# A change to a kernel

A Trainium2 kernel in raw Bass. Each change is traced through the code before it is run; then its result is given, and at the end why.

## The inputs

From the reference program:

~~~python
kernel_name = 'mk_macaron_d1_jaxref_r8_368061'
_drawn_inputs = setup_inputs
def setup_inputs(seed: int=0):
    np.random.seed(seed)
    _w = jnp.asarray
    def _L0_attn_setup():
        import jax, jax.numpy as jnp
        import numpy as np
        B, T, D = (8, 512, 128)
        def log_g(x):
            return jnp.where(x >= 0, jnp.log(jnp.maximum(x, 0) + 0.5), -jax.nn.softplus(-x))
        key = jax.random.key(seed)
        kx, kf, ki, kh = jax.random.split(key, 4)
        s = 1.0 / np.sqrt(D).astype(np.float32)
        return {'x': jax.random.normal(kx, (B, T, D), dtype=jnp.float32), 'Wf': jax.random.normal(kf, (D, D), dtype=jnp.float32) * s, 'Wi': jax.random.normal(ki, (D, D), dtype=jnp.float32) * s, 'Wh': jax.random.normal(kh, (D, D), dtype=jnp.float32) * s}
    _L0_attn_in = _L0_attn_setup()
    def _L0_ffn_setup():
        import jax, jax.numpy as jnp
        import numpy as np
        EPS = 1e-08
        def _ternary_linear(x, w):
            alpha = jnp.mean(jnp.abs(w))
            w_t = jnp.sign(w) * (jnp.abs(w) > 0.5 * alpha).astype(w.dtype)
            w_q = w + jax.lax.stop_gradient(w_t - w)
            d = x.shape[-1]
            rms = jnp.sqrt(jnp.sum(x * x, axis=-1, keepdims=True)) / jnp.sqrt(jnp.asarray(d, x.dtype))
            x_norm = x / (rms + EPS)
            return jnp.einsum('bsd,fd->bsf', x_norm, w_q)
        key = jax.random.key(seed)
        k1, k2, k3 = jax.random.split(key, 3)
        d_model, d_ff = (128, 512)
        B, S = (4, 512)
        x = jax.random.normal(k1, (B, S, d_model), dtype=jnp.float32)
        w_up = jax.random.normal(k2, (d_ff, d_model), dtype=jnp.float32) * 0.02
        w_down = jax.random.normal(k3, (d_model, d_ff), dtype=jnp.float32) * 0.02
        return {'x': x, 'w_up': w_up, 'w_down': w_down}
    _L0_ffn_in = _L0_ffn_setup()
    _d = {'L0_attn_x': _L0_attn_in['x'], 'L0_attn_Wf': _L0_attn_in['Wf'], 'L0_attn_Wi': _L0_attn_in['Wi'], 'L0_attn_Wh': _L0_attn_in['Wh'], 'L0_ffn_w_up': _L0_ffn_in['w_up'], 'L0_ffn_w_down': _L0_ffn_in['w_down']}
    _x0 = _d['L0_attn_x']
    _d['L0_attn_x'] = jax.random.normal(jax.random.fold_in(jax.random.key(seed), 1), (32, 256, 128), dtype=_x0.dtype)
    del _x0
    return _d
def setup_inputs(seed=0):
    import zlib
    import numpy as np
    out = dict(_drawn_inputs(seed))
    spreads = {}
    factors = {}
    for name, (base, spread) in spreads.items():
        noise = np.random.default_rng([zlib.crc32(name.encode()), seed]).standard_normal(out[name].shape)
        drawn = base * np.exp(spread * noise) if base else spread * noise
        out[name] = jnp.asarray(drawn.astype(out[name].dtype))
    for name, factor in factors.items():
        out[name] = (out[name] * factor).astype(out[name].dtype)
    return out
~~~

## The kernel

This version passes the check below.

~~~python
from contextlib import ExitStack
import concourse.bass as bass
from concourse import mybir
F32 = mybir.dt.float32
F16 = mybir.dt.float16
BF16 = mybir.dt.bfloat16
ALU = mybir.AluOpType
ACT = mybir.ActivationFunctionType
AXIS = mybir.AxisListType
P = 128
TILES = 4
GT = TILES * P
LN_EPS = 1e-5
RMS_EPS = 1e-8
H_SPLIT = 256.0
XN_SPLIT = 4096.0
POOL_TILES = 2
HALF = P // 2
OFF_DIAGONAL = -float(2 ** 60)
def build_macaron(nc, x_in, w_f, w_i, w_h, w_up, w_down, x_out):
    batch, seq, d = x_in.shape
    dff = w_up.shape[0]
    chunks = dff // P
    tiles = batch * seq // P
    groups = tiles // TILES
    assert d == P and chunks == 4 and GT % seq == 0 and groups % 2 == 0
    x_src = x_in.rearrange("b s d -> (b s) d").rearrange("(n p) d -> p n d", p=P)
    x_dst = x_out.rearrange("b s d -> (b s) d").rearrange("(n p) d -> p n d", p=P)
    with ExitStack() as ctx:
        def sb(name, shape, dt=F32):
            return ctx.enter_context(nc.sbuf_tensor(name, shape, dt))
        def sem(name):
            return ctx.enter_context(nc.semaphore(name))
        X = sb("X", [P, tiles, d])
        ident = sb("ident", [P, P])
        ident16 = sb("ident16", [P, P], BF16)
        off_diag = sb("off_diag", [P, TILES, HALF], BF16)
        ones = sb("ones", [P, P])
        half = sb("half", [P, 4 * TILES])
        minus_half = sb("minus_half", [P, TILES])
        up_raw = sb("up_raw", [P, chunks, d])
        down_raw = sb("down_raw", [P, dff])
        gate_raw = sb("gate_raw", [P, 3, d])
        below = sb("below", [P, dff])
        up_t = sb("up_t", [P, dff])
        down_t = sb("down_t", [P, dff])
        abs_sum = sb("abs_sum", [P, 2])
        limit = sb("limit", [P, 4])
        up_w = sb("up_w", [P, dff], F16)
        down_w = sb("down_w", [P, chunks, d], F16)
        gate_w = sb("gate_w", [P, 3, d])
        st = sb("st", [P, 3, 2, TILES, 6])
        mv = [sb(f"mv{l}", [P, tiles, 2]) for l in range(3)]
        neg_mean = [sb(f"neg_mean{l}", [P, tiles]) for l in range(3)]
        shift = sb("shift", [P, tiles])
        rstd = [sb(f"rstd{l}", [P, tiles]) for l in range(3)]
        var_eps = [sb(f"var_eps{l}", [P, 2, 4 * TILES]) for l in range(3)]
        root = [sb(f"root{l}", [P, 2, 4 * TILES]) for l in range(3)]
        den = [sb(f"den{l}", [P, 2, 2 * TILES]) for l in range(3)]
        xn = sb("xn", [P, 2, TILES, d])
        xt_hi = sb("xt_hi", [P, 2, GT], F16)
        xt_lo = sb("xt_lo", [P, 2, GT], F16)
        h_hi = sb("h_hi", [P, 2, chunks, GT], F16)
        h_lo = sb("h_lo", [P, 2, chunks, GT], F16)
        h_half = sb("h_half", [P, 2, chunks, GT], F16)
        square_junk = sb("square_junk", [P, 2, TILES, P], BF16)
        ssq = sb("ssq", [P, 2, TILES])
        rms = sb("rms", [P, 2, TILES])
        rms_den = sb("rms_den", [P, 2, TILES])
        y_scale = sb("y_scale", [P, 2, TILES])
        xt = sb("xt", [P, 2, GT])
        sig_h = sb("sig_h", [P, 2, GT])
        sig_i = sb("sig_i", [P, 2, GT])
        cand = sb("cand", [P, 2, GT])
        inject = sb("inject", [P, 2, GT])
        hidden = sb("hidden", [P, 2, GT])
        T = ctx.enter_context(nc.psum_tensor("T", [P, GT], F32))
        G = ctx.enter_context(nc.psum_tensor("G", [P, TILES, P], F32))
        U01 = ctx.enter_context(nc.psum_tensor("U01", [P, 2, GT], F32))
        U23 = ctx.enter_context(nc.psum_tensor("U23", [P, 2, GT], F32))
        Y = ctx.enter_context(nc.psum_tensor("Y", [P, 2, TILES, d], F32))
        U = [U01, U23]
        Z = [[U01[:, 0, :], U01[:, 1, :], U23[:, 0, :]],
             [U23[:, 1, :], Y[:, 0].rearrange("p t d -> p (t d)"), Y[:, 1].rearrange("p t d -> p (t d)")]]
        O = G
        x_loaded = [sem(f"x_loaded{g}") for g in range(groups)]
        x_stored = sem("x_stored")
        w_up_loaded, w_down_loaded, w_gate_loaded = sem("w_up_loaded"), sem("w_down_loaded"), sem("w_gate_loaded")
        consts_set, ident_zero = sem("consts_set"), sem("ident_zero")
        wsum_done, wtotal_done, limit_done = sem("wsum_done"), sem("wtotal_done"), sem("limit_done")
        mask_done = sem("mask_done")
        below_done, ternary_done = sem("below_done"), sem("ternary_done")
        w_turned, w_taken = sem("w_turned"), sem("w_taken")
        stats_done = [sem(f"stats_done{l}") for l in range(3)]
        mv_done = [sem(f"mv_done{l}") for l in range(3)]
        var_set = [sem(f"var_set{l}") for l in range(3)]
        root_done = [sem(f"root_done{l}") for l in range(3)]
        den_done = [sem(f"den_done{l}") for l in range(3)]
        rstd_done = [sem(f"rstd_done{l}") for l in range(3)]
        shift_done, xn_act_ready = sem("shift_done"), sem("xn_act_ready")
        xn_ready, xt_ready, xt_taken, hi_ready = sem("xn_ready"), sem("xt_ready"), sem("xt_taken"), sem("hi_ready")
        up_ready, gelu_done = sem("up_ready"), sem("gelu_done")
        h_hi_done, h_lo_done, h_half_done = sem("h_hi_done"), sem("h_lo_done"), sem("h_half_done")
        gram_done, ssq_done, rms_ready = sem("gram_done"), sem("ssq_done"), sem("rms_ready")
        rms_den_done, y_scale_done = sem("rms_den_done"), sem("y_scale_done")
        down_done, ffn_added = sem("down_done"), sem("ffn_added")
        gate_ready, sig_done, cand_done = sem("gate_ready"), sem("sig_done"), sem("cand_done")
        inject_done, scan_done = sem("inject_done"), sem("scan_done")
        turned_back, rnn_added = sem("turned_back"), sem("rnn_added")
        block = ctx.enter_context(nc.Block())
        def cols(g, n=TILES):
            return slice(g * TILES, g * TILES + n)
        def links(l):
            return [(l, g, 1) for g in range(groups if l == 1 else 4)] + \
                   [(l, g, 2) for g in range(groups if l == 1 else 4, groups, 2)]
        def link_of(l, g):
            return next(i for i, (_, first, n) in enumerate(links(l)) if first <= g < first + n)
        def by_both(n):
            return groups + 2 <= n < 2 * groups
        def of_ffn(F):
            return F % groups
        @block.sync
        def _(sp):
            for g in range(groups):
                if g == 2:
                    sp.wait_ge(w_up_loaded, 16)
                    sp.wait_ge(w_down_loaded, 16)
                sp.dma_start(X[:, cols(g), :], x_src[:, cols(g), :]).then_inc(x_loaded[g], 16)
            for g in range(groups):
                sp.wait_ge(ffn_added, groups + g + 1)
                sp.dma_start(x_dst[:, cols(g), :], X[:, cols(g), :]).then_inc(x_stored, 16)
            sp.wait_ge(x_stored, 16 * groups)
        @block.gpsimd
        def _(pool):
            eng = nc.gpsimd
            eng.memset(ident[:], 0.0).then_inc(ident_zero, 1)
            eng.memset(ones[:], 1.0).then_inc(consts_set, 1)
            eng.memset(half[:], 0.5).then_inc(consts_set, 1)
            eng.memset(minus_half[:], -0.5).then_inc(consts_set, 1)
            pool.wait_ge(ident_zero, 1)
            eng.affine_select(out=ident[:], in_=ident[:], compare_op=ALU.not_equal, fill=1.0, base=0,
                              pattern=[[-1, P]], channel_multiplier=1).then_inc(consts_set, 1)
            def gram_constants():
                eng.memset(ident16[:], 0.0).then_inc(ident_zero, 1)
                eng.memset(off_diag[:], OFF_DIAGONAL).then_inc(ident_zero, 1)
                pool.wait_ge(ident_zero, 3)
                eng.affine_select(out=ident16[:], in_=ident16[:], compare_op=ALU.not_equal, fill=1.0, base=0,
                                  pattern=[[-1, P]], channel_multiplier=1).then_inc(consts_set, 1)
                for n in range(2):
                    eng.affine_select(out=off_diag[:], in_=off_diag[:], compare_op=ALU.not_equal, fill=0.0, base=-n * HALF,
                                      pattern=[[0, TILES], [-1, HALF]], channel_multiplier=1).then_inc(mask_done, 1)
                    pool.wait_ge(mask_done, n + 1)
            def ln_roots(i, l, first, n):
                w, par, s = n * TILES, i % 2, XN_SPLIT ** -2
                var = mv[l][:, cols(first, w), 1]
                pool.wait_ge(mv_done[l], i + 1)
                eng.tensor_scalar(var_eps[l][:, par, 0:w], var, s * RMS_EPS ** 2, LN_EPS * s * RMS_EPS ** 2,
                                  ALU.mult, ALU.add).then_inc(var_set[l], 1)
                eng.tensor_scalar(var_eps[l][:, par, w:2 * w], var, s, 1.0, ALU.mult, ALU.mult).then_inc(var_set[l], 1)
                eng.tensor_scalar(neg_mean[l][:, cols(first, w)], mv[l][:, cols(first, w), 0], -1.0, 1.0,
                                  ALU.mult, ALU.mult).then_inc(var_set[l], 1)
                pool.wait_ge(var_set[l], 3 * (i + 1))
                eng.tensor_tensor(root[l][:, par, 0:2 * w], var_eps[l][:, par, 0:2 * w], half[:, 0:2 * w],
                                  ALU.pow).then_inc(root_done[l], 1)
                pool.wait_ge(root_done[l], i + 1)
                eng.tensor_tensor(den[l][:, par, 0:w], root[l][:, par, 0:w], root[l][:, par, w:2 * w],
                                  ALU.add).then_inc(den_done[l], 1)
            def rnn_scales(g):
                pool.wait_ge(var_set[1], 2 * (g + 1))
                eng.tensor_tensor(rstd[1][:, cols(g)], var_eps[1][:, g % 2, 0:TILES], minus_half[:],
                                  ALU.pow).then_inc(rstd_done[1], 1)
                pool.wait_ge(rstd_done[1], g + 1)
                eng.tensor_tensor(shift[:, cols(g)], neg_mean[1][:, cols(g)], rstd[1][:, cols(g)],
                                  ALU.mult).then_inc(shift_done, 1)
            def norm(n):
                l, g = divmod(n, groups)
                pool.wait_ge(rstd_done[l], link_of(l, g) + 1)
                if n >= 2:
                    pool.wait_ge(xt_ready, n - 1)
                for t in range(POOL_TILES if by_both(n) else TILES):
                    c = g * TILES + t
                    m = eng.tensor_scalar(xn[:, n % 2, t, :], X[:, c, :], neg_mean[l][:, c:c + 1], rstd[l][:, c:c + 1],
                                          ALU.add, ALU.mult)
                m.then_inc(xn_ready, 1)
            def rms_step(F):
                par = F % 2
                pool.wait_ge(ssq_done, F + 1)
                eng.tensor_tensor(rms[:, par, :], ssq[:, par, :], half[:, 0:TILES], ALU.pow).then_inc(rms_ready, 1)
                pool.wait_ge(rms_ready, F + 1)
                eng.tensor_scalar(rms_den[:, par, :], rms[:, par, :], 2.0 * (2.0 / dff) ** 0.5, 2.0 * H_SPLIT * RMS_EPS,
                                  ALU.mult, ALU.add).then_inc(rms_den_done, 1)
            def inject_step(g):
                pool.wait_ge(cand_done, g + 1)
                pool.wait_ge(sig_done, 3 * g + 2)
                if g >= 2:
                    pool.wait_ge(scan_done, g - 1)
                eng.tensor_tensor(inject[:, g % 2, :], sig_i[:, g % 2, :], cand[:, g % 2, :], ALU.mult).then_inc(inject_done, 1)
            gram_constants()
            ln_roots(0, *links(0)[0])
            norm(0)
            ln_roots(1, *links(0)[1])
            norm(1)
            ln_roots(2, *links(0)[2])
            for s in range(0, 3 * groups):
                k, r, q = s, s - groups, s - 2 * groups
                if s + 2 < 3 * groups:
                    norm(s + 2)
                if 0 <= r < groups:
                    inject_step(r)
                if 0 <= s - 13 < groups:
                    rnn_scales(s - 13)
                if k == 0:
                    ln_roots(3, *links(0)[3])
                if k + 4 < groups and k % 2 == 1:
                    ln_roots(link_of(0, k + 3), *links(0)[link_of(0, k + 3)])
                if 0 <= s - 28 < groups and (s < 32 or s % 2 == 0):
                    ln_roots(link_of(2, s - 28), *links(2)[link_of(2, s - 28)])
                if 0 <= k - 1 < groups:
                    rms_step(k - 1)
                if 0 <= q - 1 < groups:
                    rms_step(q - 1 + groups)
            rms_step(2 * groups - 1)
        @block.scalar
        def _(act):
            eng = nc.scalar
            eng.dma_start(up_raw[:], w_up.rearrange("(c p) d -> p c d", p=P)).then_inc(w_up_loaded, 16)
            eng.dma_start(down_raw[:], w_down).then_inc(w_down_loaded, 16)
            for n, w in enumerate((w_h, w_i, w_f)):
                eng.dma_start(gate_raw[:, n, :], w).then_inc(w_gate_loaded, 16)
            act.preload_act_table(ACT.Gelu)
            def high_part(F):
                n = F if F < groups else F + groups
                act.wait_ge(xt_ready, n + 1)
                if F >= 2:
                    act.wait_ge(up_ready, 2 * F - 2)
                eng.copy(xt_hi[:, F % 2, :], T[:]).then_inc(hi_ready, 1)
            def rnn_moments(g):
                act.wait_ge(mv_done[1], g + 1)
                if g >= 2:
                    act.wait_ge(rstd_done[1], g - 1)
                eng.activation(var_eps[1][:, g % 2, 0:TILES], mv[1][:, cols(g), 1], ACT.Copy, bias=LN_EPS).then_inc(var_set[1], 1)
                eng.mul(neg_mean[1][:, cols(g)], mv[1][:, cols(g), 0], -1.0).then_inc(var_set[1], 1)
            def norm_rest(n):
                g = n - groups
                act.wait_ge(shift_done, g + 1)
                act.wait_ge(xt_ready, n - 1)
                for t in range(POOL_TILES, TILES):
                    c = g * TILES + t
                    m = eng.activation(xn[:, n % 2, t, :], X[:, c, :], ACT.Identity, bias=shift[:, c:c + 1],
                                       scale=rstd[1][:, c:c + 1])
                m.then_inc(xn_act_ready, 1)
            def gelu(F, part):
                act.wait_ge(up_ready, 2 * F + part + 1)
                eng.activation(U[part][:], U[part][:], ACT.Gelu, scale=1.0 / XN_SPLIT).then_inc(gelu_done, 1)
            def h_high(F, part):
                act.wait_ge(gelu_done, 2 * F + part + 1)
                if F >= 2:
                    act.wait_ge(down_done, F - 1)
                eng.mul(h_hi[:, F % 2, 2 * part:2 * part + 2, :], U[part][:], H_SPLIT).then_inc(h_hi_done, 1)
            def copy_turned(g):
                act.wait_ge(xt_ready, groups + g + 1)
                if g >= 2:
                    act.wait_ge(gate_ready, 3 * (g - 1))
                eng.copy(xt[:, g % 2, :], T[:]).then_inc(xt_taken, 1)
            def gate(g, n):
                act.wait_ge(gate_ready, 3 * g + n + 1)
                if n == 1 and g >= 2:
                    act.wait_ge(inject_done, g - 1)
                out = (sig_h[:, g % 2, :], sig_i[:, g % 2, :], Z[g % 2][2])[n]
                eng.activation(out, Z[g % 2][n], ACT.Sigmoid).then_inc(sig_done, 1)
            def turned(n):
                if groups <= n < 2 * groups:
                    copy_turned(n - groups)
                elif n < 3 * groups:
                    high_part(n if n < groups else n - groups)
            def sum_squares(F):
                act.wait_ge(gram_done, F + 1)
                if F >= 2:
                    act.wait_ge(rms_ready, F - 1)
                for t in range(TILES):
                    m = eng.activation(square_junk[:, F % 2, t, 0:HALF], G[:, t, 0:HALF], ACT.Relu, accum_out=ssq[:, F % 2, t:t + 1])
                m.then_inc(ssq_done, 1)
            def ffn(F, n_next):
                gelu(F, 0)
                turned(n_next)
                h_high(F, 0)
                gelu(F, 1)
                h_high(F, 1)
                if F not in (0, groups):
                    sum_squares(F - 1)
            act.wait_ge(w_turned, 1)
            eng.copy(up_w[:], Y[:, 0].rearrange("p t d -> p (t d)")).then_inc(w_taken, 1)
            high_part(0)
            act.wait_ge(w_turned, 2)
            eng.copy(gate_w[:], G[:, 0:3, :]).then_inc(w_taken, 1)
            for k in range(groups):
                if k == 1:
                    act.wait_ge(w_turned, 3)
                    eng.copy(down_w[:], Y[:, 1]).then_inc(w_taken, 1)
                ffn(k, k + 1)
                if k >= 12:
                    rnn_moments(k - 12)
            act.preload_act_table(ACT.Sigmoid)
            for r in range(groups):
                if r + 1 < groups:
                    turned(groups + r + 1)
                for n in range(3):
                    gate(r, n)
                if r == 0:
                    sum_squares(groups - 1)
                if by_both(groups + r + 2):
                    norm_rest(groups + r + 2)
                if r + 4 < groups:
                    rnn_moments(r + 4)
            act.preload_act_table(ACT.Gelu)
            turned(2 * groups)
            for k in range(groups):
                ffn(groups + k, 2 * groups + k + 1)
            sum_squares(2 * groups - 1)
        @block.tensor
        def _(pe):
            pe.wait_ge(consts_set, 4)
            pe.wait_ge(wsum_done, 2)
            pe.matmul(G[:, 0, 0:2], ones[:], abs_sum[:], start=True, stop=True).then_inc(wtotal_done, 1)
            pe.wait_ge(ternary_done, 1)
            for c in range(chunks):
                m = pe.transpose(Y[:, 0, c, :], up_t[:, c * P:(c + 1) * P], ident[:])
            m.then_inc(w_turned, 1)
            def turn(n):
                pe.wait_ge(xn_ready, n + 1)
                if by_both(n):
                    pe.wait_ge(xn_act_ready, n - groups - 1)
                if n >= 1:
                    pe.wait_ge(xt_taken, n)
                for t in range(TILES):
                    m = pe.transpose(T[:, t * P:(t + 1) * P], xn[:, n % 2, t, :], ident[:])
                m.then_inc(xt_ready, 1)
            def up(F, part):
                n = F if F < groups else F + groups
                if part == 0:
                    pe.wait_ge(xt_taken, n + 1)
                if F == 0:
                    pe.wait_ge(w_taken, 1)
                elif F == groups:
                    pe.wait_ge(sig_done, 3 * groups - 4 + 2 * part)
                    pe.wait_ge(cand_done, groups - 1 + part)
                    pe.wait_ge(scan_done, groups - 1)
                else:
                    pe.wait_ge(h_lo_done, 2 * F + part - 1)
                for c in range(2):
                    f0 = (2 * part + c) * P
                    pe.matmul(U[part][:, c, :], up_w[:, f0:f0 + P], xt_hi[:, F % 2, :], start=True, stop=False)
                    m = pe.matmul(U[part][:, c, :], up_w[:, f0:f0 + P], xt_lo[:, F % 2, :], start=False, stop=True)
                m.then_inc(up_ready, 1)
            def gram(F):
                par = F % 2
                pe.wait_ge(h_lo_done, 2 * F + 2)
                pe.wait_ge(h_half_done, 2 * F + 2)
                if F == 0:
                    pe.wait_ge(consts_set, 5)
                    pe.wait_ge(mask_done, 2)
                    pe.wait_ge(w_taken, 2)
                elif F == groups:
                    pe.wait_ge(rnn_added, groups)
                if F >= 1:
                    pe.wait_ge(ssq_done, F)
                for n in range(2):
                    pe.matmul(G[n * HALF:(n + 1) * HALF, :, 0:HALF], ident16[:, n * HALF:(n + 1) * HALF], off_diag[:],
                              start=True, stop=False, tile_position=(0, n * HALF))
                for t in range(TILES):
                    for c in range(chunks):
                        last = t == TILES - 1 and c == chunks - 1
                        for part in (h_half, h_lo):
                            for n in range(2):
                                i = slice(t * P + n * HALF, t * P + (n + 1) * HALF)
                                m = pe.matmul(G[n * HALF:(n + 1) * HALF, t, 0:HALF], h_hi[:, par, c, i], part[:, par, c, i],
                                              start=False, stop=last and part is h_lo, tile_position=(0, n * HALF))
                m.then_inc(gram_done, 1)
            def down(F):
                par = F % 2
                if F == 0:
                    pe.wait_ge(w_taken, 3)
                if F >= 2:
                    pe.wait_ge(ffn_added, F - 1)
                for t in range(TILES):
                    for c in range(chunks):
                        for part in (h_hi, h_lo):
                            m = pe.matmul(Y[:, par, t, :], part[:, par, c, t * P:(t + 1) * P], down_w[:, c, :],
                                          start=(c == 0 and part is h_hi), stop=(c == chunks - 1 and part is h_lo))
                m.then_inc(down_done, 1)
            def gates(g):
                pe.wait_ge(xt_taken, groups + g + 1)
                if g >= 2:
                    pe.wait_ge(cand_done, g - 1)
                    pe.wait_ge(sig_done, 3 * (g - 1))
                    pe.wait_ge(scan_done, g - 1)
                elif g == 0:
                    pe.wait_ge(h_lo_done, 2 * groups)
                for n in range(3):
                    if g == 1 and n >= 1:
                        pe.wait_ge(ffn_added, groups - 2 + n)
                    pe.matmul(Z[g % 2][n], gate_w[:, n, :], xt[:, g % 2, :], start=True, stop=True).then_inc(gate_ready, 1)
            def turn_back(g):
                pe.wait_ge(scan_done, g + 1)
                if g == 0:
                    pe.wait_ge(ssq_done, groups)
                else:
                    pe.wait_ge(rnn_added, g)
                for t in range(TILES):
                    m = pe.transpose(O[:, t, :], hidden[:, g % 2, t * P:(t + 1) * P], ident[:])
                m.then_inc(turned_back, 1)
            turn(0)
            pe.wait_ge(w_gate_loaded, 48)
            pe.wait_ge(limit_done, 1)
            for n in range(3):
                m = pe.transpose(G[:, n, :], gate_raw[:, n, :], ident[:])
            m.then_inc(w_turned, 1)
            up(0, 0)
            turn(1)
            up(0, 1)
            pe.wait_ge(ternary_done, 2)
            for c in range(chunks):
                m = pe.transpose(Y[:, 1, c, :], down_t[:, c * P:(c + 1) * P], ident[:])
            m.then_inc(w_turned, 1)
            for k in range(1, groups):
                up(k, 0)
                turn(k + 1)
                up(k, 1)
                gram(k - 1)
                down(k - 1)
            for r in range(groups):
                turn(groups + r + 1)
                gates(r)
                if r >= 1:
                    turn_back(r - 1)
                if r == 0:
                    gram(groups - 1)
                    down(groups - 1)
            up(groups, 0)
            turn(2 * groups + 1)
            up(groups, 1)
            turn_back(groups - 1)
            for k in range(1, groups):
                up(groups + k, 0)
                if k + 1 < groups:
                    turn(2 * groups + k + 1)
                up(groups + k, 1)
                gram(groups + k - 1)
                down(groups + k - 1)
            gram(2 * groups - 1)
            down(2 * groups - 1)
        @block.vector
        def _(dve):
            vec = nc.vector
            def weight_sum(n):
                dve.wait_ge((w_up_loaded, w_down_loaded)[n], 16)
                vec.tensor_reduce(abs_sum[:, n:n + 1], down_raw[:] if n else up_raw[:].rearrange("p c d -> p (c d)"),
                                  AXIS.X, ALU.add, apply_absolute_value=True).then_inc(wsum_done, 1)
            def weight_limits():
                dve.wait_ge(wtotal_done, 1)
                for n in range(2):
                    for sign in range(2):
                        m = vec.tensor_scalar(limit[:, 2 * n + sign:2 * n + sign + 1], G[:, 0, n:n + 1],
                                              (0.5 if sign == 0 else -0.5) / (dff * d), None, ALU.mult)
                m.then_inc(limit_done, 1)
                dve.wait_ge(limit_done, 1)
            def ternary_below(n, raw):
                if n:
                    dve.wait_ge(ternary_done, n)
                vec.tensor_scalar(below[:], raw, limit[:, 2 * n + 1:2 * n + 2], None, ALU.is_lt).then_inc(below_done, 1)
            def ternary(n, raw, out):
                dve.wait_ge(below_done, n + 1)
                vec.scalar_tensor_tensor(out=out[:], in0=raw, scalar=limit[:, 2 * n:2 * n + 1], in1=below[:],
                                         op0=ALU.is_gt, op1=ALU.subtract).then_inc(ternary_done, 1)
            def stats(l, g):
                if l == 0:
                    dve.wait_ge(x_loaded[g], 16)
                elif l == 1:
                    dve.wait_ge(ffn_added, g + 1)
                else:
                    dve.wait_ge(rnn_added, g + 1)
                for t in range(TILES):
                    m = vec.bn_stats(st[:, l, g % 2, t, :], X[:, g * TILES + t, :])
                m.then_inc(stats_done[l], 1)
            def mean_var(l, g):
                dve.wait_ge(stats_done[l], g + 1)
                for t in range(TILES):
                    m = vec.bn_aggr(mv[l][:, g * TILES + t, :], st[:, l, g % 2, t, :])
                _, first, n = links(l)[link_of(l, g)]
                if g == first + n - 1:
                    m.then_inc(mv_done[l], 1)
            def scales(i, l, first, n):
                dve.wait_ge(den_done[l], i + 1)
                vec.reciprocal(rstd[l][:, cols(first, n * TILES)], den[l][:, i % 2, 0:n * TILES]).then_inc(rstd_done[l], 1)
            def low_part(F):
                dve.wait_ge(hi_ready, F + 1)
                vec.tensor_tensor(xt_lo[:, F % 2, :], T[:], xt_hi[:, F % 2, :], ALU.subtract).then_inc(xt_taken, 1)
            def h_low(F, part):
                dve.wait_ge(h_hi_done, 2 * F + part + 1)
                vec.scalar_tensor_tensor(out=h_lo[:, F % 2, 2 * part:2 * part + 2, :], in0=U[part][:], scalar=H_SPLIT,
                                         in1=h_hi[:, F % 2, 2 * part:2 * part + 2, :],
                                         op0=ALU.mult, op1=ALU.subtract).then_inc(h_lo_done, 1)
            def h_halves(F, part):
                dve.wait_ge(h_hi_done, 2 * F + part + 1)
                if F >= 2:
                    dve.wait_ge(gram_done, F - 1)
                vec.tensor_scalar(h_half[:, F % 2, 2 * part:2 * part + 2, :], h_hi[:, F % 2, 2 * part:2 * part + 2, :],
                                  0.5, None, ALU.mult).then_inc(h_half_done, 1)
            def scale_y(F):
                dve.wait_ge(rms_den_done, F + 1)
                vec.reciprocal(y_scale[:, F % 2, :], rms_den[:, F % 2, :]).then_inc(y_scale_done, 1)
            def add_ffn(F):
                dve.wait_ge(y_scale_done, F + 1)
                dve.wait_ge(down_done, F + 1)
                for t in range(TILES):
                    xt_ = X[:, of_ffn(F) * TILES + t, :]
                    m = vec.scalar_tensor_tensor(out=xt_, in0=Y[:, F % 2, t, :], scalar=y_scale[:, F % 2, t:t + 1], in1=xt_,
                                                 op0=ALU.mult, op1=ALU.add)
                m.then_inc(ffn_added, 1)
            def candidate(g):
                dve.wait_ge(sig_done, 3 * g + 1)
                if g >= 2:
                    dve.wait_ge(inject_done, g - 1)
                vec.scalar_tensor_tensor(out=cand[:, g % 2, :], in0=Z[g % 2][0], scalar=0.5, in1=sig_h[:, g % 2, :],
                                         op0=ALU.add, op1=ALU.max).then_inc(cand_done, 1)
            def scan(g):
                dve.wait_ge(inject_done, g + 1)
                dve.wait_ge(sig_done, 3 * g + 3)
                if g >= 2:
                    dve.wait_ge(turned_back, g - 1)
                for b in range(GT // seq):
                    part = slice(b * seq, (b + 1) * seq)
                    m = vec.tensor_tensor_scan(hidden[:, g % 2, part], Z[g % 2][2][:, part], inject[:, g % 2, part],
                                               0.5, ALU.mult, ALU.add)
                m.then_inc(scan_done, 1)
            def add_rnn(g):
                dve.wait_ge(turned_back, g + 1)
                vec.tensor_tensor(X[:, cols(g), :], O[:], X[:, cols(g), :], ALU.add).then_inc(rnn_added, 1)
            def finish_ffn(k, q):
                for j, E in ((k - 2, k - 2), (q - 2, groups + q - 2)):
                    if 0 <= j < groups:
                        scale_y(E)
                        add_ffn(E)
            stats(0, 0)
            mean_var(0, 0)
            weight_sum(0)
            weight_sum(1)
            weight_limits()
            ternary_below(0, up_raw[:].rearrange("p c d -> p (c d)"))
            scales(0, *links(0)[0])
            ternary(0, up_raw[:].rearrange("p c d -> p (c d)"), up_t)
            stats(0, 1)
            mean_var(0, 1)
            stats(0, 2)
            mean_var(0, 2)
            low_part(0)
            scales(1, *links(0)[1])
            ternary_below(1, down_raw[:])
            ternary(1, down_raw[:], down_t)
            stats(0, 3)
            mean_var(0, 3)
            scales(2, *links(0)[2])
            for s in range(0, 3 * groups + 2):
                k, r, q = s, s - groups, s - 2 * groups
                F = k if k < groups else groups + q
                in_ffn = 0 <= k < groups or 0 <= q < groups
                if k + 4 < groups:
                    stats(0, k + 4)
                    mean_var(0, k + 4)
                if 0 <= r - 1 < groups:
                    scan(r - 1)
                if not in_ffn:
                    finish_ffn(k, q)
                if 0 <= r < groups:
                    candidate(r)
                if 0 <= s - 24 < groups:
                    stats(2, s - 24)
                    mean_var(2, s - 24)
                if in_ffn:
                    if F + 1 not in (groups, 2 * groups):
                        low_part(F + 1)
                    finish_ffn(k, q)
                    h_low(F, 0)
                    h_halves(F, 0)
                if in_ffn:
                    h_low(F, 1)
                    h_halves(F, 1)
                if 0 <= s - 11 < groups:
                    stats(1, s - 11)
                    mean_var(1, s - 11)
                if 0 <= r - 1 < groups:
                    add_rnn(r - 1)
                if r == groups - 1:
                    low_part(groups)
                if k == 0:
                    scales(3, *links(0)[3])
                if k + 4 < groups and k % 2 == 1:
                    scales(link_of(0, k + 3), *links(0)[link_of(0, k + 3)])
                if 0 <= s - 28 < groups and (s < 32 or s % 2 == 0):
                    scales(link_of(2, s - 28), *links(2)[link_of(2, s - 28)])
def kernel(**inputs):
    import numpy as np
    import concourse.bacc as bacc
    from concourse.bass_utils import run_bass_kernel_spmd as run
    names = ["L0_attn_x", "L0_attn_Wf", "L0_attn_Wi", "L0_attn_Wh", "L0_ffn_w_up", "L0_ffn_w_down"]
    nc = bacc.Bacc("TRN2", target_bir_lowering=False, num_devices=1)
    arrays, args = {}, []
    for name in names:
        a = np.ascontiguousarray(inputs[name])
        arrays[f"in_{name}"] = a
        args.append(nc.dram_tensor(f"in_{name}", a.shape, mybir.dt.from_np(a.dtype), kind="ExternalInput").ap())
    out = nc.dram_tensor("out_x", arrays["in_L0_attn_x"].shape, F32, kind="ExternalOutput").ap()
    build_macaron(nc, *args, out)
    return run(nc, [arrays], core_ids=[0]).results[0]["out_x"]
~~~

## The check

Each version is built for the chip and then run in the instruction-level simulator with its race detector on. The run must end, and the outputs must be finite and agree with the reference within bounds. A version can fail by a data race, a semaphore race, a deadlock, NaN or inf, wrong values, a read of memory that it has not written, or a refusal by the build. The simulator fills memory that was never written with NaN and refuses most reads of bytes that still belong to an earlier tile. The race detector takes semaphore waits and drains, with what follows from them, as order. Queue order serves between TensorE's matmuls and transposes, except in the row-tile case below; on another engine it does not order a compute instruction's write after an earlier compute instruction's read, whatever the distance. It also counts as data races, when nothing orders them, two engines on one PSUM bank and 32-partition quadrant, reads included; two matmuls from different row tiles of one tiling mode into one bank and quadrant; and two Pool instructions in which different Q7 cores both read or both write the same 16 partitions, the cores being counted from each operand's start partition. A wait on an engine's compute instruction covers its earlier compute instructions. Most reads of SBUF or PSUM bytes last written under another tensor's name are refused, padding included.

## Change 1, to the kernel above

~~~diff
--- before.py
+++ after.py
@@ -50,12 +50,12 @@
         down_w = sb("down_w", [P, chunks, d], F16)
         gate_w = sb("gate_w", [P, 3, d])
         st = sb("st", [P, 3, 2, TILES, 6])
-        mv = [sb(f"mv{l}", [P, tiles, 2]) for l in range(3)]
+        mv = [sb(f"mv{l}", [P, tiles, 3]) for l in range(3)]
         neg_mean = [sb(f"neg_mean{l}", [P, tiles]) for l in range(3)]
         shift = sb("shift", [P, tiles])
         rstd = [sb(f"rstd{l}", [P, tiles]) for l in range(3)]
-        var_eps = [sb(f"var_eps{l}", [P, 2, 4 * TILES]) for l in range(3)]
-        root = [sb(f"root{l}", [P, 2, 4 * TILES]) for l in range(3)]
+        var_eps = sb("var_eps", [P, 2, TILES])
+        root = [sb(f"root{l}", [P, 2, 2 * TILES, 2]) for l in range(3)]
         den = [sb(f"den{l}", [P, 2, 2 * TILES]) for l in range(3)]
         xn = sb("xn", [P, 2, TILES, d])
         xt_hi = sb("xt_hi", [P, 2, GT], F16)
@@ -66,7 +66,7 @@
         square_junk = sb("square_junk", [P, 2, TILES, P], BF16)
         ssq = sb("ssq", [P, 2, TILES])
         rms = sb("rms", [P, 2, TILES])
-        rms_den = sb("rms_den", [P, 2, TILES])
+        rms_den = sb("rms_den", [P, 4, TILES])
         y_scale = sb("y_scale", [P, 2, TILES])
         xt = sb("xt", [P, 2, GT])
         sig_h = sb("sig_h", [P, 2, GT])
@@ -111,8 +111,8 @@
         def cols(g, n=TILES):
             return slice(g * TILES, g * TILES + n)
         def links(l):
-            return [(l, g, 1) for g in range(groups if l == 1 else 4)] + \
-                   [(l, g, 2) for g in range(groups if l == 1 else 4, groups, 2)]
+            singles = 4 if l == 0 else groups
+            return [(l, g, 1) for g in range(singles)] + [(l, g, 2) for g in range(singles, groups, 2)]
         def link_of(l, g):
             return next(i for i, (_, first, n) in enumerate(links(l)) if first <= g < first + n)
         def by_both(n):
@@ -151,23 +151,21 @@
                                       pattern=[[0, TILES], [-1, HALF]], channel_multiplier=1).then_inc(mask_done, 1)
                     pool.wait_ge(mask_done, n + 1)
             def ln_roots(i, l, first, n):
-                w, par, s = n * TILES, i % 2, XN_SPLIT ** -2
-                var = mv[l][:, cols(first, w), 1]
+                w, par = n * TILES, i % 2
                 pool.wait_ge(mv_done[l], i + 1)
-                eng.tensor_scalar(var_eps[l][:, par, 0:w], var, s * RMS_EPS ** 2, LN_EPS * s * RMS_EPS ** 2,
+                eng.tensor_scalar(mv[l][:, cols(first, w), 2], mv[l][:, cols(first, w), 1], RMS_EPS ** 2, LN_EPS * RMS_EPS ** 2,
                                   ALU.mult, ALU.add).then_inc(var_set[l], 1)
-                eng.tensor_scalar(var_eps[l][:, par, w:2 * w], var, s, 1.0, ALU.mult, ALU.mult).then_inc(var_set[l], 1)
                 eng.tensor_scalar(neg_mean[l][:, cols(first, w)], mv[l][:, cols(first, w), 0], -1.0, 1.0,
                                   ALU.mult, ALU.mult).then_inc(var_set[l], 1)
-                pool.wait_ge(var_set[l], 3 * (i + 1))
-                eng.tensor_tensor(root[l][:, par, 0:2 * w], var_eps[l][:, par, 0:2 * w], half[:, 0:2 * w],
+                pool.wait_ge(var_set[l], 2 * (i + 1))
+                eng.tensor_tensor(root[l][:, par, 0:w, :], mv[l][:, cols(first, w), 1:3], half[:, 0:2 * w].rearrange("p (t e) -> p t e", e=2),
                                   ALU.pow).then_inc(root_done[l], 1)
                 pool.wait_ge(root_done[l], i + 1)
-                eng.tensor_tensor(den[l][:, par, 0:w], root[l][:, par, 0:w], root[l][:, par, w:2 * w],
+                eng.tensor_tensor(den[l][:, par, 0:w], root[l][:, par, 0:w, 0], root[l][:, par, 0:w, 1],
                                   ALU.add).then_inc(den_done[l], 1)
             def rnn_scales(g):
                 pool.wait_ge(var_set[1], 2 * (g + 1))
-                eng.tensor_tensor(rstd[1][:, cols(g)], var_eps[1][:, g % 2, 0:TILES], minus_half[:],
+                eng.tensor_tensor(rstd[1][:, cols(g)], var_eps[:, g % 2, :], minus_half[:],
                                   ALU.pow).then_inc(rstd_done[1], 1)
                 pool.wait_ge(rstd_done[1], g + 1)
                 eng.tensor_tensor(shift[:, cols(g)], neg_mean[1][:, cols(g)], rstd[1][:, cols(g)],
@@ -187,7 +185,7 @@
                 pool.wait_ge(ssq_done, F + 1)
                 eng.tensor_tensor(rms[:, par, :], ssq[:, par, :], half[:, 0:TILES], ALU.pow).then_inc(rms_ready, 1)
                 pool.wait_ge(rms_ready, F + 1)
-                eng.tensor_scalar(rms_den[:, par, :], rms[:, par, :], 2.0 * (2.0 / dff) ** 0.5, 2.0 * H_SPLIT * RMS_EPS,
+                eng.tensor_scalar(rms_den[:, F % 4, :], rms[:, par, :], 2.0 * ((1.0 if F < groups else 2.0) / dff) ** 0.5, 2.0 * H_SPLIT * RMS_EPS,
                                   ALU.mult, ALU.add).then_inc(rms_den_done, 1)
             def inject_step(g):
                 pool.wait_ge(cand_done, g + 1)
@@ -203,6 +201,10 @@
             ln_roots(2, *links(0)[2])
             for s in range(0, 3 * groups):
                 k, r, q = s, s - groups, s - 2 * groups
+                if 0 <= k - 2 < groups:
+                    rms_step(k - 2)
+                if 0 <= q - 2 < groups:
+                    rms_step(q - 2 + groups)
                 if s + 2 < 3 * groups:
                     norm(s + 2)
                 if 0 <= r < groups:
@@ -213,12 +215,9 @@
                     ln_roots(3, *links(0)[3])
                 if k + 4 < groups and k % 2 == 1:
                     ln_roots(link_of(0, k + 3), *links(0)[link_of(0, k + 3)])
-                if 0 <= s - 28 < groups and (s < 32 or s % 2 == 0):
+                if 0 <= s - 28 < groups:
                     ln_roots(link_of(2, s - 28), *links(2)[link_of(2, s - 28)])
-                if 0 <= k - 1 < groups:
-                    rms_step(k - 1)
-                if 0 <= q - 1 < groups:
-                    rms_step(q - 1 + groups)
+            rms_step(2 * groups - 2)
             rms_step(2 * groups - 1)
         @block.scalar
         def _(act):
@@ -233,22 +232,20 @@
                 act.wait_ge(xt_ready, n + 1)
                 if F >= 2:
                     act.wait_ge(up_ready, 2 * F - 2)
-                eng.copy(xt_hi[:, F % 2, :], T[:]).then_inc(hi_ready, 1)
+                eng.mul(xt_hi[:, F % 2, :], T[:], XN_SPLIT).then_inc(hi_ready, 1)
             def rnn_moments(g):
                 act.wait_ge(mv_done[1], g + 1)
                 if g >= 2:
                     act.wait_ge(rstd_done[1], g - 1)
-                eng.activation(var_eps[1][:, g % 2, 0:TILES], mv[1][:, cols(g), 1], ACT.Copy, bias=LN_EPS).then_inc(var_set[1], 1)
+                eng.activation(var_eps[:, g % 2, :], mv[1][:, cols(g), 1], ACT.Copy, bias=LN_EPS).then_inc(var_set[1], 1)
                 eng.mul(neg_mean[1][:, cols(g)], mv[1][:, cols(g), 0], -1.0).then_inc(var_set[1], 1)
-            def norm_rest(n):
+            def norm_tile(n, t):
                 g = n - groups
                 act.wait_ge(shift_done, g + 1)
                 act.wait_ge(xt_ready, n - 1)
-                for t in range(POOL_TILES, TILES):
-                    c = g * TILES + t
-                    m = eng.activation(xn[:, n % 2, t, :], X[:, c, :], ACT.Identity, bias=shift[:, c:c + 1],
-                                       scale=rstd[1][:, c:c + 1])
-                m.then_inc(xn_act_ready, 1)
+                c = g * TILES + t
+                eng.activation(xn[:, n % 2, t, :], X[:, c, :], ACT.Identity, bias=shift[:, c:c + 1],
+                               scale=rstd[1][:, c:c + 1]).then_inc(xn_act_ready, 1)
             def gelu(F, part):
                 act.wait_ge(up_ready, 2 * F + part + 1)
                 eng.activation(U[part][:], U[part][:], ACT.Gelu, scale=1.0 / XN_SPLIT).then_inc(gelu_done, 1)
@@ -302,18 +299,19 @@
                     rnn_moments(k - 12)
             act.preload_act_table(ACT.Sigmoid)
             for r in range(groups):
-                if r + 1 < groups:
-                    turned(groups + r + 1)
-                for n in range(3):
-                    gate(r, n)
+                turned(groups + r + 1)
+                gate(r, 0)
+                if by_both(groups + r + 2):
+                    norm_tile(groups + r + 2, 2)
+                gate(r, 1)
+                if by_both(groups + r + 2):
+                    norm_tile(groups + r + 2, 3)
+                gate(r, 2)
                 if r == 0:
                     sum_squares(groups - 1)
-                if by_both(groups + r + 2):
-                    norm_rest(groups + r + 2)
                 if r + 4 < groups:
                     rnn_moments(r + 4)
             act.preload_act_table(ACT.Gelu)
-            turned(2 * groups)
             for k in range(groups):
                 ffn(groups + k, 2 * groups + k + 1)
             sum_squares(2 * groups - 1)
@@ -329,7 +327,7 @@
             def turn(n):
                 pe.wait_ge(xn_ready, n + 1)
                 if by_both(n):
-                    pe.wait_ge(xn_act_ready, n - groups - 1)
+                    pe.wait_ge(xn_act_ready, 2 * (n - groups - 1))
                 if n >= 1:
                     pe.wait_ge(xt_taken, n)
                 for t in range(TILES):
@@ -344,7 +342,8 @@
                 elif F == groups:
                     pe.wait_ge(sig_done, 3 * groups - 4 + 2 * part)
                     pe.wait_ge(cand_done, groups - 1 + part)
-                    pe.wait_ge(scan_done, groups - 1)
+                    if part == 1:
+                        pe.wait_ge(scan_done, groups - 1)
                 else:
                     pe.wait_ge(h_lo_done, 2 * F + part - 1)
                 for c in range(2):
@@ -355,7 +354,8 @@
             def gram(F):
                 par = F % 2
                 pe.wait_ge(h_lo_done, 2 * F + 2)
-                pe.wait_ge(h_half_done, 2 * F + 2)
+                if F >= groups:
+                    pe.wait_ge(h_half_done, 2 * (F - groups) + 2)
                 if F == 0:
                     pe.wait_ge(consts_set, 5)
                     pe.wait_ge(mask_done, 2)
@@ -370,11 +370,11 @@
                 for t in range(TILES):
                     for c in range(chunks):
                         last = t == TILES - 1 and c == chunks - 1
-                        for part in (h_half, h_lo):
+                        for left, right in ((h_hi, h_hi), (h_hi, h_lo), (h_lo, h_hi)) if F < groups else ((h_hi, h_half), (h_hi, h_lo)):
                             for n in range(2):
                                 i = slice(t * P + n * HALF, t * P + (n + 1) * HALF)
-                                m = pe.matmul(G[n * HALF:(n + 1) * HALF, t, 0:HALF], h_hi[:, par, c, i], part[:, par, c, i],
-                                              start=False, stop=last and part is h_lo, tile_position=(0, n * HALF))
+                                m = pe.matmul(G[n * HALF:(n + 1) * HALF, t, 0:HALF], left[:, par, c, i], right[:, par, c, i],
+                                              start=False, stop=last and (left is h_lo if F < groups else right is h_lo), tile_position=(0, n * HALF))
                 m.then_inc(gram_done, 1)
             def down(F):
                 par = F % 2
@@ -473,19 +473,14 @@
                 vec.scalar_tensor_tensor(out=out[:], in0=raw, scalar=limit[:, 2 * n:2 * n + 1], in1=below[:],
                                          op0=ALU.is_gt, op1=ALU.subtract).then_inc(ternary_done, 1)
             def stats(l, g):
-                if l == 0:
-                    dve.wait_ge(x_loaded[g], 16)
-                elif l == 1:
-                    dve.wait_ge(ffn_added, g + 1)
-                else:
-                    dve.wait_ge(rnn_added, g + 1)
+                dve.wait_ge(x_loaded[g], 16)
                 for t in range(TILES):
                     m = vec.bn_stats(st[:, l, g % 2, t, :], X[:, g * TILES + t, :])
                 m.then_inc(stats_done[l], 1)
             def mean_var(l, g):
                 dve.wait_ge(stats_done[l], g + 1)
                 for t in range(TILES):
-                    m = vec.bn_aggr(mv[l][:, g * TILES + t, :], st[:, l, g % 2, t, :])
+                    m = vec.bn_aggr(mv[l][:, g * TILES + t, 0:2], st[:, l, g % 2, t, :])
                 _, first, n = links(l)[link_of(l, g)]
                 if g == first + n - 1:
                     m.then_inc(mv_done[l], 1)
@@ -494,21 +489,24 @@
                 vec.reciprocal(rstd[l][:, cols(first, n * TILES)], den[l][:, i % 2, 0:n * TILES]).then_inc(rstd_done[l], 1)
             def low_part(F):
                 dve.wait_ge(hi_ready, F + 1)
-                vec.tensor_tensor(xt_lo[:, F % 2, :], T[:], xt_hi[:, F % 2, :], ALU.subtract).then_inc(xt_taken, 1)
+                vec.scalar_tensor_tensor(out=xt_lo[:, F % 2, :], in0=T[:], scalar=XN_SPLIT, in1=xt_hi[:, F % 2, :],
+                                         op0=ALU.mult, op1=ALU.subtract).then_inc(xt_taken, 1)
             def h_low(F, part):
                 dve.wait_ge(h_hi_done, 2 * F + part + 1)
                 vec.scalar_tensor_tensor(out=h_lo[:, F % 2, 2 * part:2 * part + 2, :], in0=U[part][:], scalar=H_SPLIT,
                                          in1=h_hi[:, F % 2, 2 * part:2 * part + 2, :],
                                          op0=ALU.mult, op1=ALU.subtract).then_inc(h_lo_done, 1)
             def h_halves(F, part):
+                if F < groups:
+                    return
                 dve.wait_ge(h_hi_done, 2 * F + part + 1)
-                if F >= 2:
+                if F >= groups + 2:
                     dve.wait_ge(gram_done, F - 1)
                 vec.tensor_scalar(h_half[:, F % 2, 2 * part:2 * part + 2, :], h_hi[:, F % 2, 2 * part:2 * part + 2, :],
                                   0.5, None, ALU.mult).then_inc(h_half_done, 1)
             def scale_y(F):
                 dve.wait_ge(rms_den_done, F + 1)
-                vec.reciprocal(y_scale[:, F % 2, :], rms_den[:, F % 2, :]).then_inc(y_scale_done, 1)
+                vec.reciprocal(y_scale[:, F % 2, :], rms_den[:, F % 4, :]).then_inc(y_scale_done, 1)
             def add_ffn(F):
                 dve.wait_ge(y_scale_done, F + 1)
                 dve.wait_ge(down_done, F + 1)
@@ -536,6 +534,17 @@
             def add_rnn(g):
                 dve.wait_ge(turned_back, g + 1)
                 vec.tensor_tensor(X[:, cols(g), :], O[:], X[:, cols(g), :], ALU.add).then_inc(rnn_added, 1)
+            later = [(l, g, t) for l in (1, 2) for g in range(groups) for t in range(TILES)]
+            def later_stats(s):
+                room = 0 if s < 3 else 2 if s < groups - 4 else 6 if s < groups else 4 if s < 2 * groups else 2
+                for _ in range(min(room, len(later))):
+                    l, g, t = later.pop(0)
+                    if t == 0:
+                        dve.wait_ge(ffn_added if l == 1 else rnn_added, g + 1)
+                    m = vec.bn_stats(st[:, l, g % 2, t, :], X[:, g * TILES + t, :])
+                    if t == TILES - 1:
+                        m.then_inc(stats_done[l], 1)
+                        mean_var(l, g)
             def finish_ffn(k, q):
                 for j, E in ((k - 2, k - 2), (q - 2, groups + q - 2)):
                     if 0 <= j < groups:
@@ -567,37 +576,31 @@
                 if k + 4 < groups:
                     stats(0, k + 4)
                     mean_var(0, k + 4)
+                if k + 3 < groups and k >= 2 and k % 2 == 0:
+                    scales(link_of(0, k + 2), *links(0)[link_of(0, k + 2)])
+                if 0 <= s - 29 < groups:
+                    scales(s - 29, *links(2)[s - 29])
                 if 0 <= r - 1 < groups:
                     scan(r - 1)
                 if not in_ffn:
                     finish_ffn(k, q)
                 if 0 <= r < groups:
                     candidate(r)
-                if 0 <= s - 24 < groups:
-                    stats(2, s - 24)
-                    mean_var(2, s - 24)
+                if r == groups - 1:
+                    low_part(groups)
                 if in_ffn:
                     if F + 1 not in (groups, 2 * groups):
                         low_part(F + 1)
-                    finish_ffn(k, q)
                     h_low(F, 0)
                     h_halves(F, 0)
-                if in_ffn:
                     h_low(F, 1)
                     h_halves(F, 1)
-                if 0 <= s - 11 < groups:
-                    stats(1, s - 11)
-                    mean_var(1, s - 11)
+                    finish_ffn(k, q)
+                later_stats(s)
                 if 0 <= r - 1 < groups:
                     add_rnn(r - 1)
-                if r == groups - 1:
-                    low_part(groups)
                 if k == 0:
                     scales(3, *links(0)[3])
-                if k + 4 < groups and k % 2 == 1:
-                    scales(link_of(0, k + 3), *links(0)[link_of(0, k + 3)])
-                if 0 <= s - 28 < groups and (s < 32 or s % 2 == 0):
-                    scales(link_of(2, s - 28), *links(2)[link_of(2, s - 28)])
 def kernel(**inputs):
     import numpy as np
     import concourse.bacc as bacc
~~~

### Trace

1. Hunks, with groups=16, tiles=64, TILES=4.
 - `mv` gains a third column. `var_eps` becomes one [P,2,4] buffer. `root` becomes [P,2,8,2]. `rms_den` gets 4 slots.
 - `links(2)` becomes 16 singles. `links(0)` stays 4 singles plus 6 pairs, and `links(1)` stays 16 singles.
 - `ln_roots` writes mv column 2, waits `var_set` at 2(i+1) and drops the 4096 scale. `rnn_scales` uses the new `var_eps`.
 - `rms_step` uses slot F%4, has a new factor, and for F<16 moves to the head of iteration F+2.
 - ACT: `high_part` multiplies by 4096. `norm_tile` replaces `norm_rest`, placed between gates. `turned(32)` moves into r=15.
 - PE: `xn_act_ready` is counted in twos. `up(16,0)` drops its scan wait. `gram` uses three products for F<16.
 - DVE: `mean_var` writes 0:2. `low_part` is scaled. `h_halves` runs only for F>=16. `later_stats` is new. `scales`, `finish_ffn` and `low_part(16)` move.

2. Arithmetic of the norm. `root` takes sqrt(var) and sqrt(1e-16·var+1e-21), and `den` is their sum. Previously both were divided by 4096, so `xn` was 4096 times larger. Now `T` is multiplied by 4096 in `high_part`, and `low_part` forms T·4096 − hi. Gelu's `scale=1.0 / XN_SPLIT` still matches. 1e-21 is a normal fp32. The scale is a power of two, so the fp16 halves are the same size as before.

3. Operands. Output `root[..., 0:w, :]` is (P,w,2), `mv[..., 1:3]` is (P,w,2), and `half[:, 0:2w]` rearranged is (P,w,2). For w=8 that takes 16 columns of `half`, which has 16. Column 1 comes from bn_aggr under `mv_done`. Column 2 comes from Pool under `var_set >= 2(i+1)`. Both are written before the read.

4. Reuse of `root`/`den` slots. Link i+2 overwrites what link i used. For l=2, `ln_roots(i+2)` is at Pool s=i+30, and `norm(32+i)` earlier in that iteration waits `rstd_done[2] >= i+1`, which follows scales(i) and so den(i). For l=0, link 4 at s=1 comes after norm(3), which waits 4. Link 5 at s=3 comes after norm(5), which waits 5. Closed.

5. Gram. Full hi·hi + hi·lo + lo·hi is the sum of squares. The other form gives half of it. The factors 1/dff and 2/dff agree with that. The 2^60 mask dwarfs sums near 1e9. `stop` falls on left=h_lo at F<16 and right=h_lo otherwise, which is the last pair each time. All products contract over 128 rows, so only the column tile differs. `h_half_done` is 2(F−16)+2, and F=16 gives 2, its first two increments. `h_half` slot reuse at F=18 waits gram_done 17, which is gram(16).

6. Does ACT overwrite `h_hi` while DVE reads it, with `h_half` gone for F<16? `h_high(F)` waits `down_done F-1`. down(F−2) follows gram(F−2), which waits h_lo_done and, for F−2>=16, h_half_done. Closed.

7. `rms_den` slot F%4: rms_step(F) needs ssq_done F+1, hence gram(F). On PE that follows down(F−1), which waited ffn_added F−2, set by add_ffn(F−3). That covers scale_y(F−4). Pool calls give F=0..15 at s=2..17, F=16..29 at s=34..47, then 30 and 31. The count is complete.

8. `y_scale` is written by DVE and read by DVE two steps before. Some `ffn_added` waits on DVE are now sparse. Is reciprocal(F) ordered after add_ffn(F−2)'s read? add_ffn(F−1) waits `y_scale_done >= F`, incremented by scale_y(F−1), which sits after add_ffn(F−2). A wait covers earlier instructions, so this is ordered.

9. `later_stats`: 128 items. s=3..11 takes 18, s=12..15 takes 24 (42), s=16..31 takes 64 (106), and the last 22 go at s=32..42.
 - l=1: group 0 starts at s=3, and ffn_added 1 comes at s=2. s=15 covers groups 9 and 10, while ffn_added is 14. Group 15 ends at s=21; its ffn_added 16 comes at s=17.
 - l=2: group g starts at s=21+g up to group 10, and add_rnn(g) is at 17+g. Group 10 ends at s=32, 11 at s=34 and 15 at s=42. Pool needs group 15 at s=43, DVE scales it at s=44.
 No wait is placed ahead of its own producer.

10. `st` reuse: bn_stats of g follows mean_var(g−1), whose wait on stats_done g covers bn_aggr(g−2). X reuse: stats(1,g) precedes add_rnn(g), and stats(2,15) at s=42 precedes add_ffn(31) at s=49, each with the stats_done wait between. RAW on X is held by the ffn_added or rnn_added wait at t==0.

11. Moments. rnn_moments(g) needs mv_done[1] g+1. g=0 at ACT k=12 needs DVE s=4, and g=15 at r=11 needs s=21. The `var_eps` slot is guarded by rstd_done[1] g−1.

12. `norm_tile(18,2)` at r=0 waits shift_done 3, which is rnn_scales(2) at Pool s=15. That iteration needs rms_step(13) and norm(17), that is ACT ffn(14) and turn(15); both lie before. In general, Pool s=r+15 needs inject(r−1), whose gates ACT finished at r−1 and whose candidate DVE issues at s=r+15 behind only earlier work. No cycle. turn(18) waits 2, turn(31) waits 28, and fourteen groups of two give 28.

13. Moved `scales`. DVE s=2 needs Pool s=1: norm(3), then ln_roots link 4 with stats(0,5) from DVE s=1. DVE s=4 needs Pool s=3, whose rms_step(1) needs ACT ffn(2) and gram(1). Those use DVE results up to s=1, and norm(5) uses scales at s=2. Link 9 is taken at k=12, after stats(0,15) at k=11. For l=2, DVE s=35 needs Pool s=34: rms_step(16) needs gram(16), needing rnn_added 16 from DVE s=32, and norm(36) needs turn(34), needing low_part(17) from DVE s=32. Runs.

14. The r=15 corner. ACT turned(32) waits xt_ready 33. PE turn(32) stands before gates(15) and needs xt_taken 32 (copy_turned(15), ACT r=14) and norm(32), Pool s=30 with scales(0) at DVE s=29. Then gate(15,0), candidate(15), low_part(16) with hi_ready 17. No circle. The 32nd and 33rd increments of xt_taken come from different engines, but turn(32) orders them.

15. `up(16,0)` writes U01 = Z[0][0], Z[0][1]. Its readers are gate(14,0) and gate(14,1) (sig_done 44) and candidate(14) (cand_done 15). scan(14) reads U23[:,0], written only by part 1, which keeps scan_done 15, sig_done 46 and cand_done 16. The skill's PSUM page makes collisions a matter of bank and quadrant, and these banks differ.

16. `finish_ffn` after h_low: down(k−1) needs add_ffn(k−3) from DVE k−1, and up(k+1,0) needs h_low(k,0). add_ffn(k−2) needs down(k−2) from PE k−1 and rms_step(k−2) at Pool s=k. DVE k's own h_low comes earlier and depends on neither. At s=17, rms_step(15) needs sum_squares(15), issued at ACT r=0 after gates that do not need Pool s=17. Closed.

17. Weighing: counts, slots, algebra and cross-engine order all close. The riskiest access is the `y_scale` rewrite, with DVE's `ffn_added` waits thinned; `dve.wait_ge(y_scale_done, F + 1)` in the preceding add_ffn closes it. Forecast: the version should pass.

Verdict before the run: it passes the check (chance of passing: 88 in 100).

### Result

The version passed the check. It also gave the right result on a Trainium2 chip.

## Why change 1 passed

A near version failed with a data race:

~~~text
RaceCondition: Single-core race (core 0)
WRITE(rms_den) without proper synchronization with prior op READ(rms_den) which is DVE instruction #273, but this WRITE is only synchronized with DVE instructions through #272.
Prior Instruction I-6781 : DVE Reciprocal wait:S[rms_den_done]>=11 out=[dt.float32@y_scale_set:[[8, 128], [1, 4]]] in=[dt.float32@rms_den_set:[[8, 128], [1, 4]]]  update:S[y_scale_done]++1
[cut]
~~~

From that version to this one:

~~~diff
--- before.py
+++ after.py
@@ -67,5 +67,5 @@
         ssq = sb("ssq", [P, 2, TILES])
         rms = sb("rms", [P, 2, TILES])
-        rms_den = sb("rms_den", [P, 2, TILES])
+        rms_den = sb("rms_den", [P, 4, TILES])
         y_scale = sb("y_scale", [P, 2, TILES])
         xt = sb("xt", [P, 2, GT])
@@ -186,5 +186,5 @@
                 eng.tensor_tensor(rms[:, par, :], ssq[:, par, :], half[:, 0:TILES], ALU.pow).then_inc(rms_ready, 1)
                 pool.wait_ge(rms_ready, F + 1)
-                eng.tensor_scalar(rms_den[:, par, :], rms[:, par, :], 2.0 * ((1.0 if F < groups else 2.0) / dff) ** 0.5, 2.0 * H_SPLIT * RMS_EPS,
+                eng.tensor_scalar(rms_den[:, F % 4, :], rms[:, par, :], 2.0 * ((1.0 if F < groups else 2.0) / dff) ** 0.5, 2.0 * H_SPLIT * RMS_EPS,
                                   ALU.mult, ALU.add).then_inc(rms_den_done, 1)
             def inject_step(g):
@@ -507,5 +507,5 @@
             def scale_y(F):
                 dve.wait_ge(rms_den_done, F + 1)
-                vec.reciprocal(y_scale[:, F % 2, :], rms_den[:, F % 2, :]).then_inc(y_scale_done, 1)
+                vec.reciprocal(y_scale[:, F % 2, :], rms_den[:, F % 4, :]).then_inc(y_scale_done, 1)
             def add_ffn(F):
                 dve.wait_ge(y_scale_done, F + 1)
~~~

The tight spot is Pool's overwrite of `rms_den` against DVE's earlier reciprocal. Change 1 puts `finish_ffn(k, q)` after `h_low(F, 1)`. The named read waits `rms_den_done>=11`, so it is `scale_y(10)`. With two slots, the write that hits it is likely `rms_step(12)`. That write waits `ssq_done` 13, hence gram(12), whose `h_lo_done` 26 reaches only `h_low(12, 1)`, the instruction just before that reciprocal. This fits "#273 ... only through #272". `down(11)` adds only add_ffn(9). For smaller even F, `ln_roots` at Pool s=F+1 waits on statistics issued after the reciprocal. That ends at F=12, because `k + 4 < groups` fails at k=13.

Now `rms_den[:, F % 4, :]` makes rms_step(12) overwrite F=8's slot. In general down(F−1) precedes gram(F) on PE and waits `ffn_added` F−2, that is add_ffn(F−3), issued after scale_y(F−4). In the kernel before the change, `finish_ffn` stood before `h_low`, so `h_lo_done` covered the read with two slots.

The rule, from the check and the message: a write needs semaphore order after an earlier read on another engine, and a wait covers only instructions up to the one awaited.

The trace in hindsight. The forecast was right. Step 7 decided it: the chain gram(F), down(F−1), add_ffn(F−3), scale_y(F−4) is what makes four slots safe. Step 17 named the `y_scale` rewrite as riskiest; the near run shows that `rms_den` had the thin margin.

Step 16 is false where it says h_low "depends on neither". h_low(k) waits on h_high(k), whose `down_done` k−1 is down(k−2). No cycle follows, since down(k−2), with what stands before it on PE, needs nothing from DVE later than s=k−2: add_ffn(k−4), low_part(k−1) and h_low(k−2, 1) are all issued there.

The pass settles, for the simulator, the slot and deadlock doubts of steps 4 to 16. The chip gave the right result as well.

To carry over. When a consumer is moved later than the instruction whose semaphore used to cover its read, recount for each reused slot the last instruction the overwriting engine is known to be behind, including the trips where a helper chain such as `ln_roots` has stopped.
